# A change to a kernel

A Trainium2 kernel in raw Bass. Each change is traced through the code before it is run; then its result is given, and at the end why.

## The inputs

From the reference program:

~~~python
kernel_name = 'mk_macaron_d1_jaxref_r8_f1ea65'
~~~

The reference program's inputs, by name, type and shape:

~~~text
L0_attn_x: float32 [16, 512, 128]
L0_attn_w_q: float32 [128, 1024]
L0_attn_w_k: float32 [128, 1024]
L0_attn_w_v: float32 [128, 1024]
L0_attn_w_proj: float32 [1024, 128]
L0_attn_b_proj: float32 [128]
L0_attn_ln_gamma: float32 [128]
L0_attn_ln_beta: float32 [128]
L0_ffn_w_gate: float32 [352, 128]
L0_ffn_w_up: float32 [352, 128]
L0_ffn_w_down: float32 [128, 352]
~~~

## The kernel

This version passes the check below. Parts that the changes do not touch are left out, as marked.

~~~python
from contextlib import ExitStack
import concourse.bass as bass
from concourse import mybir
F32 = mybir.dt.float32
F32R = mybir.dt.float32r
ALU = mybir.AluOpType
ACT = mybir.ActivationFunctionType
AX = mybir.AxisListType
B, S, D = 16, 512, 128
NH, HD = 16, 64
PAIRS = NH // 2
NP = B * PAIRS
FF = 352
T = S // 128
# ... lines 15 to 17 left out
FP = 384
FT = FP // 128
# ... lines 20 to 23 left out
class Mem:
    def __init__(self, nc, ctx):
        self.nc, self.ctx = nc, ctx
    def sb(self, name, shape, dt=F32):
        return self.ctx.enter_context(self.nc.sbuf_tensor(name, shape, dt))
    def ps(self, name, shape):
        return self.ctx.enter_context(self.nc.psum_tensor(name, shape, F32))
    def sem(self, name):
        return self.ctx.enter_context(self.nc.semaphore(name))
# ... lines 33 to 36 left out
def there(n, count):
    return not isinstance(n, int) or 0 <= n < count
def wait(eng, sem, count):
    if not isinstance(count, int) or count > 0:
        eng.wait_ge(sem, count)
# ... lines 42 to 44 left out
    max_x, divide_x, magic_x, round_x, rescale_x, turn_x = -5, -4, -4, -3, -2, -1
    gate, up = (0, 1, 2, 3), (4, 5, 6, 8)
    max_h, divide_h, magic_h, round_h, rescale_h = (6, 10), (7, 11), (7, 11), (8, 12), (9, 13)
    turn_h, down, add = (10, 12, 14, 15), 16, 17
    mom, scale, apply, turn_xm, xf, y0, beta = 18, 19, 20, 21, 22, 22, 32
class LastLayer:
    lead = -1
    mom, scale, apply, gamma = 14, 16, 17, 18
    mom_x, scale_x, apply_x = 19, 20, 22
    max_x, divide_x, magic_x, round_x, rescale_x, turn_x = 24, 25, 25, 26, 27, 28
    gate, up = (29, 30, 31, 32), (33, 34, 38, 40)
    max_h, divide_h, magic_h, round_h, rescale_h = (36, 43), (40, 44), (42, 46), (47, 48), (48, 49)
    turn_h, down, add = (49, 50, 51, 52), 54, 55
def batch_at(layer, slot, b, t):
    c = b + layer.lead - slot // 32
    return [c] if slot % 32 == t and 0 <= c < B else []
# ... lines 61 to 64 left out
def half(n):
    return slice(64 * n, 64 * n + 64)
def tiles(ap):
    return ap.rearrange("p (t d) -> p t d", t=T)
def each_tile(ap):
    return ap[:, :].rearrange("p (o d) -> p o d", o=1).broadcast_to([128, T, D])
class Norm:
    def __init__(self, mem, name, eps):
        self.eps = eps
        self.stats = mem.sb(f"{name}_stats", [128, T, 6])
        self.mv = mem.sb(f"{name}_mv", [128, T, 2])
        self.mean = mem.sb(f"{name}_mean", [128, T])
        self.var = mem.sb(f"{name}_var", [128, T])
        self.rstd = mem.sb(f"{name}_rstd", [128, T])
        self.off = mem.sb(f"{name}_off", [128, T])
        self.s_stats = mem.sem(f"{name}_s_stats")
        self.s_mom = mem.sem(f"{name}_s_mom")
        self.s_var = mem.sem(f"{name}_s_var")
        self.s_rstd = mem.sem(f"{name}_s_rstd")
        self.s_off = mem.sem(f"{name}_s_off")
        self.s_out = mem.sem(f"{name}_s_out")
    def moments(self, nc, dve, c, src):
# ... lines 87 to 92 left out
        for t in range(T):
            ins = v.bn_aggr(self.mv[:, t, :], self.stats[:, t, :])
# ... lines 95 to 104 left out
    def apply(self, nc, act, c, dst, src):
        act.wait_ge(self.s_off, c + 1)
        for t in range(T):
            ins = nc.scalar.activation(dst[:, t * D:(t + 1) * D], src[:, t * D:(t + 1) * D], ACT.Identity,
                                       scale=self.rstd[:, t:t + 1], bias=self.off[:, t:t + 1])
        ins.then_inc(self.s_out, 1)
class Quant:
    def __init__(self, mem, name, n):
        self.amax, self.scale, self.tie, self.inv = (
            mem.sb(f"{name}_{k}", [128, n]) for k in ("amax", "scale", "tie", "inv"))
        self.s_amax = mem.sem(f"{name}_s_amax")
        self.s_scales = mem.sem(f"{name}_s_scales")
        self.s_inv = mem.sem(f"{name}_s_inv")
        self.s_scaled = mem.sem(f"{name}_s_scaled")
        self.s_magic = mem.sem(f"{name}_s_magic")
        self.s_added = mem.sem(f"{name}_s_added")
        self.s_grid = mem.sem(f"{name}_s_grid")
        self.s_quant = mem.sem(f"{name}_s_quant")
    def maxima(self, nc, dve, c, val, b):
        v = nc.vector
        v.tensor_reduce(self.amax[:, b], blocks(val), AX.X, ALU.max, apply_absolute_value=True).then_inc(self.s_amax, 1)
        dve.wait_ge(self.s_amax, c + 1)
        v.tensor_scalar(self.tie[:, b], self.amax[:, b], SIXTH_TIE, 1e-12, ALU.mult, ALU.max)
        v.tensor_scalar(self.scale[:, b], self.amax[:, b], -SIXTH, -1e-12, ALU.mult, ALU.min).then_inc(self.s_scales, 1)
        dve.wait_ge(self.s_scales, c + 1)
        v.reciprocal(self.inv[:, b], self.tie[:, b]).then_inc(self.s_inv, 1)
    def divide(self, nc, pool, c, val, b):
        pool.wait_ge(self.s_inv, c + 1)
        nc.gpsimd.tensor_tensor(blocks(val), blocks(val), per_block(self.inv[:, b], b.stop - b.start),
                                ALU.mult).then_inc(self.s_scaled, 1)
    def magics(self, nc, act, c, magic, val):
        act.wait_ge(self.s_scaled, c + 1)
        nc.scalar.activation(magic, val, ACT.Abs, scale=STEPS).then_inc(self.s_magic, 1)
    def round(self, nc, dve, c, magic, val):
        dve.wait_ge(self.s_magic, c + 1)
        nc.vector.scalar_tensor_tensor(val, magic, LEAST, val, ALU.max, ALU.add).then_inc(self.s_added, 1)
        dve.wait_ge(self.s_added, c + 1)
        nc.vector.scalar_tensor_tensor(val, magic, LEAST, val, ALU.max, ALU.subtract).then_inc(self.s_grid, 1)
    def rescale(self, nc, pool, c, val, b):
        pool.wait_ge(self.s_grid, c + 1)
# ... lines 145 to 163 stand in the diff
        self.s_up = mem.sem(f"{name}s_up")
        self.s_h = mem.sem(f"{name}s_h")
        self.s_hT_ps = mem.sem(f"{name}s_hT_ps")
        self.s_hT = mem.sem(f"{name}s_hT")
        self.s_down = mem.sem(f"{name}s_down")
    def apart(self, c):
        return c == self.alone
    def bank(self, c, k):
# ... lines 172 to 179 stand in the diff
        return self.nc.tensor.transpose(dst, src, self.ident[:, :])
    def pe_x(self, pe, c):
        pe.wait_ge(self.qx.s_quant, c + 1)
# ... lines 183 to 197 stand in the diff
        elif k == 0:
# ... lines 199 to 208 stand in the diff
        if k == 0:
            pe.wait_ge(self.s_h, 4 * c + 4)
# ... lines 211 to 213 left out
        for ch in range(FT):
            f0 = min(ch * 128, FF - 128)
            ins = self.nc.tensor.transpose(self.pF[:, ch * 128:(ch + 1) * 128], row[:, f0:f0 + 128], self.ident[:, :])
        ins.then_inc(self.s_hT_ps, 1)
    def pe_down(self, pe, c):
        pe.wait_ge(self.s_hT, 4 * c + 4)
        for t in range(T):
            for ch in range(FT):
                for n in range(2):
                    ins = self.nc.tensor.matmul(self.pF[half(n), t * D:(t + 1) * D],
                                                self.hqT[:, ch, t * 128 + 64 * n:t * 128 + 64 * n + 64],
                                                self.wdT[:, ch, :], start=ch == 0, stop=ch == FT - 1)
# ... lines 226 to 232 stand in the diff
    def act_h(self, act, c, k):
        act.wait_ge(self.s_hT_ps, 4 * c + k + 1)
        self.nc.scalar.activation(self.hqT[:, :, k * 128:(k + 1) * 128],
                                  self.pF[:, 0:FP].rearrange("p (c k) -> p c k", c=FT), ACT.Copy).then_inc(self.s_hT, 1)
# ... lines 237 to 243 stand in the diff
                                            ALU.add, ALU.mult).then_inc(self.s_silu, 1)
    def dve_h(self, dve, c, k):
        dve.wait_ge(self.s_up, 4 * c + k + 1)
        self.nc.vector.scalar_tensor_tensor(self.row(k), self.row(k), 0.5, self.bank(c, k)[:, 0:FF],
                                            ALU.mult, ALU.mult).then_inc(self.s_h, 1)
    def dve_max_x(self, dve, c):
# ... lines 250 to 268 stand in the diff
    out_g = out.rearrange("b (t p) d -> b p t d", p=128)
    KT = S // 128
    GP = 4
    ROUNDS = KT * (NP // GP)
    SCALE = float(HD) ** -0.5
    NW = FT * FP
# ... lines 275 to 278 left out
    def rounds_at(i, s):
        if s == 2:
            return {-1: (0,), 0: (2,)}.get(i, ())
# ... lines 282 to 290 stand in the diff
        neg_half = m.sb("neg_half", [128, T])
# ... lines 292 to 300 stand in the diff
        sel = m.sb("sel", [128, 2, 128], F32R)
        xin = m.sb("xin", [128, T * D])
# ... lines 303 to 318 stand in the diff
        REC = m.sb("REC", [128, 4, 4])
        RC = m.sb("RC", [128, 2, 4, 4], F32R)
        RROW = m.sb("RROW", [128, S], F32R)
        nmax = [m.sb(f"nmax{i}", [128, 2, KT], F32R) for i in range(2)]
        pS = m.ps("pS", [128, 2, S])
# ... lines 324 to 331 stand in the diff
        norm_x1 = Norm(m, "nx1", 1e-5)
        norm_y = Norm(m, "ny", 1e-6)
        norm_x2 = Norm(m, "nx2", 1e-5)
        s_ident = m.sem("s_ident")
        s_const = m.sem("s_const")
# ... lines 337 to 344 stand in the diff
        s_ones = m.sem("s_ones")
        s_x = m.sem("s_x")
# ... lines 347 to 352 stand in the diff
        s_x2 = m.sem("s_x2")
        s_res = m.sem("s_res")
        s_out = m.sem("s_out")
        s_q = m.sem("s_q")
        s_k = m.sem("s_k")
        s_v = m.sem("s_v")
        s_qhi = m.sem("s_qhi")
        s_khi = m.sem("s_khi")
# ... lines 361 to 370 left out
        s_ot = m.sem("s_ot")
# ... lines 372 to 378 left out
        s_rb = m.sem("s_rb")
# ... lines 380 to 385 stand in the diff
                wraw = L.h[:, 0:NW].rearrange("p (k f) -> p k f", k=3)
                sp.dma_start(tiles(xin[:, :]), x_g[0]).then_inc(s_x, 16)
                sp.wait_ge(s_pad, 1)
                for k, w in enumerate((w_gate, w_up)):
                    sp.dma_start(wraw[:, k, 0:256].rearrange("p (t d) -> p t d", t=2),
                                 w[0:256, :].rearrange("(t p) d -> p t d", p=128)).then_inc(s_wraw, 16)
                    sp.dma_start(wraw[0:FF - 256, k, 256:384], w[256:FF, :]).then_inc(s_wraw, 16)
# ... lines 393 to 399 stand in the diff
                sp.wait_ge(s_ones, 5)
                def body(b, p, bpar):
                    i = PAIRS * b + p
                    new = 1 - p % 2
                    if p % 2 == 1 and there(i - 2, NP):
                        sp.wait_ge(s_rlo, i // 2)
# ... lines 406 to 427 left out
            def _(pool):
# ... lines 429 to 442 left out
                def first_ffn(b, t):
# ... lines 444 to 447 left out
                    for c in batch_at(FirstLayer, FirstLayer.scale, b, t):
                        norm_x1.scales(nc, pool, neg_half, c)
# ... lines 450 to 456 stand in the diff
                                        ALU.add).then_inc(s_x1b, 1)
                    for c in batch_at(FirstLayer, FirstLayer.scale_x, b, t):
# ... lines 459 to 466 left out
                def last_ffn(b, t):
# ... lines 468 to 471 left out
                    for c in batch_at(LastLayer, LastLayer.scale, b, t):
                        norm_y.scales(nc, pool, neg_half, c)
# ... lines 474 to 483 stand in the diff
                        L.pool_divide_x(pool, c)
                    for c in batch_at(LastLayer, LastLayer.rescale_x, b, t):
                        L.pool_rescale_x(pool, c)
                def body(b, p, bpar):
                    i = PAIRS * b + p
                    par = p % 2
                    for s in range(KT):
# ... lines 491 to 500 left out
                        if s == 1 and there(i, NP):
                            pool.wait_ge(s_exp, 4 * i + 2)
                            wait(pool, s_l, (i - 3) // 2 + 1)
                            for hd in range(2):
                                ins = g.tensor_tensor(ES[i % 3][:, hd, :], E[0][:, hd, :], E[1][:, hd, :], ALU.add)
                            ins.then_inc(s_add, 1)
                        if s > 1 and there(i, NP):
                            pool.wait_ge(s_exp, 4 * i + s + 1)
                            pool.wait_ge(s_add, 3 * i + s - 1)
                            for hd in range(2):
                                ins = g.tensor_tensor(ES[i % 3][:, hd, :], ES[i % 3][:, hd, :], E[s][:, hd, :], ALU.add)
                            ins.then_inc(s_add, 1)
                steps(pool, body)
# ... lines 514 to 526 stand in the diff
                    for c, k in parts_behind(FirstLayer, FirstLayer.gate, b, t):
                        F.act_tanh(act, c, k)
                    for c, k in parts_behind(FirstLayer, FirstLayer.turn_h, b, t):
# ... lines 530 to 536 stand in the diff
                    for c, k in parts_behind(LastLayer, LastLayer.gate, b, t):
                        L.act_tanh(act, c, k)
                    for c, k in parts_behind(LastLayer, LastLayer.turn_h, b, t):
                        L.act_h(act, c, k)
# ... lines 541 to 549 stand in the diff
                    for c in batch_at(FirstLayer, FirstLayer.magic_x, b, t):
                        if c > 0:
                            F.act_magic_x(act, c)
                def last_ffn(b, t):
# ... lines 554 to 560 stand in the diff
                        L.act_magic_x(act, c)
                def body(b, p, bpar):
                    i = PAIRS * b + p
                    for s in range(KT):
# ... lines 565 to 567 left out
                        if there(i, NP):
                            act.wait_ge(s_scores, 4 * i + s + 1)
                            wait(act, s_pv, 4 * i - 3 + s)
                            wait(act, s_add, 3 * i - 2 + max(s - 1, 0))
# ... lines 572 to 591 stand in the diff
                        last_ffn(b, t)
                steps(act, body)
            @block.vector
            def _(dve):
# ... lines 596 to 602 left out
                for j in range(2):
                    for hd in range(2):
                        r = 2 * j + hd
                        v.tensor_tensor(sel[0:8, j, half(hd)], ident[0:8, r:r + 1].broadcast_to([8, 64]),
                                        ident[0:8, 4 + r:5 + r].broadcast_to([8, 64]), ALU.add).then_inc(s_ones, 1)
                dve.wait_ge(s_x, 16)
                norm_x.moments(nc, dve, 0, xin)
                dve.wait_ge(s_wraw, 96)
# ... lines 611 to 618 stand in the diff
                        if t == 0:
                            wait(dve, s_sh, 32 * (x - 1))
                        v.tensor_reduce(nmax[px % 2][:, :, t:t + 1], pX[:, :, :], AX.X, ALU.max,
                                        negate=True).then_inc(s_max, 1)
                def first_ffn_psum(b, t):
# ... lines 624 to 627 left out
                    for c in batch_at(FirstLayer, FirstLayer.add, b, t):
                        dve.wait_ge(F.s_down, c + 1)
                        v.tensor_tensor(X1[c % 3][:, :], F.pF[:, :], xin[:, :], ALU.add).then_inc(s_x1, 1)
                def last_ffn_psum(b, t):
                    for c, k in parts_behind(LastLayer, LastLayer.gate, b, t):
                        L.dve_silu(dve, c, k)
                    for c, k in parts_behind(LastLayer, LastLayer.up, b, t):
                        L.dve_h(dve, c, k)
                    for c in batch_at(LastLayer, LastLayer.add, b, t):
# ... lines 637 to 642 stand in the diff
                        F.dve_round_h(dve, c, k)
                    for c in batch_at(FirstLayer, FirstLayer.mom, b, t):
# ... lines 645 to 650 left out
                    for c in batch_at(FirstLayer, FirstLayer.max_x, b, t):
                        if c > 0:
                            dve.wait_ge(norm_x.s_out, c + 1)
                            F.dve_max_x(dve, c)
                    for c in batch_at(FirstLayer, FirstLayer.round_x, b, t):
# ... lines 656 to 661 stand in the diff
                        L.dve_round_h(dve, c, k)
                    for c in batch_at(LastLayer, LastLayer.mom, b, t):
                        dve.wait_ge(s_yacc, PAIRS // 2 * (c + 1))
                        norm_y.moments(nc, dve, c, Yacc[c % 2])
# ... lines 666 to 676 stand in the diff
                    for c in batch_at(LastLayer, LastLayer.max_x, b, t):
# ... lines 678 to 681 left out
                def body(b, p, bpar):
                    i = PAIRS * b + p
                    par = p % 2
                    for s in range(KT):
# ... lines 686 to 688 left out
                            v.reciprocal(REC[:, :, :], LC[:, :, :]).then_inc(s_rec, 1)
# ... lines 690 to 696 stand in the diff
                            maxima(i + 1, p + 1, s + 2)
                        else:
# ... lines 699 to 709 stand in the diff
                            dve.wait_ge(s_proj, (i - 3) // 2)
                            dve.wait_ge(s_y0, bo + 1)
                            wait(dve, s_yacc, (i - 5) // 2)
                            v.tensor_tensor(Yacc[yp][:, :], pX[:, 0, :], Yacc[yp][:, :], ALU.add).then_inc(s_yacc, 1)
# ... lines 714 to 717 left out
            def _(pe):
                pe.wait_ge(s_ident, 3)
                pe.wait_ge(L.qh.s_quant, 1)
                for k in range(3):
                    dst = (pO, pM, pX[:, 0, :])[k]
# ... lines 723 to 732 stand in the diff
                    if kt == 0:
                        pe.wait_ge(s_qlo, i + 1)
# ... lines 735 to 741 stand in the diff
                            ins = pe_.matmul(pS[:, hd, :], lhs, qq[half(hd), :], start=n == 0, stop=n == 3)
                    ins.then_inc(s_scores, 1)
                def for_maxima(x, px, t):
                    if there(x, NP):
                        if t == 0:
# ... lines 747 to 753 stand in the diff
                        ins.then_inc(s_xs, 1)
                def times_v(i, p, kt):
                    if there(i, NP):
                        of, j = (p // GP) % 2, p % GP
                        if j == 0:
                            pe.wait_ge(s_va, i + kt + 1)
                        if kt == 0:
                            wait(pe, s_ot, i)
                        if not there(i + 1, NP):
                            pe.wait_ge(s_exp, 4 * i + kt + 1)
                        for hd in range(2):
                            ins = pe_.matmul(pO[half(hd), :], VA[of][:, kt, j * 128 + 64 * hd:j * 128 + 64 * hd + 64],
                                             E[kt][:, hd, :], start=kt == 0, stop=kt == KT - 1)
                        ins.then_inc(s_pv, 1)
                def row_sums(i):
                    pe.wait_ge(s_add, 3 * i)
                    wait(pe, s_norm, min(i - 3, NP))
                    pe.wait_ge(s_klo, min(i + 3, NP))
                    for j in range(2):
                        for hd in range(2):
                            r = 32 * (2 * j + hd)
                            ins = pe_.matmul(pM[r:r + 32, :], ones[:, 0:32], ES[(i - 2 + j) % 3][:, hd, :], start=True, stop=True)
                    ins.then_inc(s_l, 1)
                def project(i, p):
# ... lines 778 to 781 left out
                    for t in range(T):
                        for j in range(2):
                            for n in range(2):
                                ins = pe_.matmul(pX[half(n), 0, t * 128:(t + 1) * 128],
                                                 ON[j][:, t * 128 + 64 * n:t * 128 + 64 * n + 64], wp[:, po + j, :],
                                                 start=j == 0, stop=j == 1)
                    ins.then_inc(s_proj, 1)
                def first_ffn(b, t):
                    for c in batch_at(FirstLayer, FirstLayer.turn_x, b, t):
                        wait(pe, s_xf, c)
                        F.pe_x(pe, c)
# ... lines 793 to 810 stand in the diff
                        wait(pe, s_res, c)
# ... lines 812 to 814 left out
                    for c, k in parts_at(LastLayer, LastLayer.up, b, t):
# ... lines 816 to 826 stand in the diff
                            scores(i, p, s)
                        if s == 3 and there(i - 3, NP):
                            pe.wait_ge(s_rrow, 128 * ((i - 1) // 2))
                            pe.wait_ge(s_lrow, min(i, NP) // 2)
                            pe.wait_ge(s_klo, min(i + 3, NP))
                            wait(pe, s_norm, i - 3)
                            pe_.matmul(pM[:, :], sel[0:64, (i - 3) % 2, :], RROW[0:64, :], start=True, stop=True).then_inc(s_rb, 1)
                        if s < 2:
# ... lines 835 to 865 stand in the diff
                                pe.wait_ge(s_norm, i - 2)
                            elif i == 2:
# ... lines 868 to 876 stand in the diff
        "L0_attn_ln_gamma", "L0_attn_ln_beta", "L0_ffn_w_gate", "L0_ffn_w_up", "L0_ffn_w_down"]
# ... lines 878 to 892 left out
~~~

## The check

Each version is built for the chip and then run in the instruction-level simulator with its race detector on. The run must end, and the outputs must be finite and agree with the reference within bounds. A version can fail by a data race, a semaphore race, a deadlock, NaN or inf, wrong values, a read of memory that it has not written, or a refusal by the build. The simulator fills memory that was never written with NaN and refuses most reads of bytes that still belong to an earlier tile. The race detector takes semaphore waits and drains, with what follows from them, as order. Queue order serves between TensorE's matmuls and transposes, except in the row-tile case below; on another engine it does not order a compute instruction's write after an earlier compute instruction's read, whatever the distance. It also counts as data races, when nothing orders them, two engines on one PSUM bank and 32-partition quadrant, reads included; two matmuls from different row tiles of one tiling mode into one bank and quadrant; and two Pool instructions in which different Q7 cores both read or both write the same 16 partitions, the cores being counted from each operand's start partition. A wait on an engine's compute instruction covers its earlier compute instructions. Most reads of SBUF or PSUM bytes last written under another tensor's name are refused, padding included.

## Change 1, to the kernel above

~~~diff
--- before.py
+++ after.py
@@ -145,19 +145,19 @@
         nc.gpsimd.tensor_tensor(blocks(val), blocks(val), per_block(self.scale[:, b], b.stop - b.start),
                                 ALU.mult).then_inc(self.s_quant, 1)
 class Ffn:
-    def __init__(self, nc, mem, name, ident, wguT, wdT, w0):
-        self.nc, self.ident, self.wguT, self.wdT, self.w0 = nc, ident, wguT, wdT, w0
+    def __init__(self, nc, mem, name, ident, wgu, wdT, w0):
+        self.nc, self.ident, self.wgu, self.wdT, self.w0 = nc, ident, wgu, wdT, w0
         self.xn = mem.sb(f"{name}xn", [128, T * D])
-        self.xm = mem.sb(f"{name}xm", [128, T * D])
-        self.xqT = mem.sb(f"{name}xqT", [128, S])
+        self.xq = [mem.sb(f"{name}xq{k}", [128, S], F32R) for k in ("hi", "lo")]
         self.h = mem.sb(f"{name}h", [128, T * FF])
-        self.mag = mem.sb(f"{name}mag", [128, T * FF])
+        self.mag = mem.sb(f"{name}mag", [128, 2 * FF])
         self.hqT = mem.sb(f"{name}hqT", [128, FT, S])
         self.pF = mem.ps(f"{name}pF", [128, S])
         self.qx = Quant(mem, f"{name}qx", T * XB)
         self.qh = Quant(mem, f"{name}qh", T * HB)
         self.s_xqT_ps = mem.sem(f"{name}s_xqT_ps")
-        self.s_xqT = mem.sem(f"{name}s_xqT")
+        self.s_xhi = mem.sem(f"{name}s_xhi")
+        self.s_xlo = mem.sem(f"{name}s_xlo")
         self.s_gate = mem.sem(f"{name}s_gate")
         self.s_tanh = mem.sem(f"{name}s_tanh")
         self.s_silu = mem.sem(f"{name}s_silu")
@@ -172,8 +172,8 @@
         return self.spare[k] if self.apart(c) else self.pF
     def row(self, k):
         return self.h[:, k * FF:(k + 1) * FF]
-    def part(self, buf, k):
-        return buf[:, 2 * k * FF:2 * (k + 1) * FF]
+    def part(self, k):
+        return self.h[:, 2 * k * FF:2 * (k + 1) * FF]
     def span(self, k):
         return slice(2 * k * HB, 2 * (k + 1) * HB)
     def pe_turn(self, dst, src):
@@ -183,15 +183,18 @@
         for t in range(T):
             ins = self.pe_turn(self.pF[:, t * D:(t + 1) * D], self.xn[:, t * D:(t + 1) * D])
         ins.then_inc(self.s_xqT_ps, 1)
+    def pe_rows(self, c, k, w):
+        rows = slice(k * 128, k * 128 + 128)
+        for n, (x, y) in enumerate(((0, 0), (0, 1), (1, 0))):
+            ins = self.nc.tensor.matmul(self.bank(c, k)[:, 0:FF], self.xq[x][:, rows], self.wgu[y][:, w, :],
+                                        start=n == 0, stop=n == 2)
+        return ins
     def pe_gate(self, pe, c, k):
         if k == 0:
-            pe.wait_ge(self.s_xqT, c + 1)
+            pe.wait_ge(self.s_xlo, c + 1)
         elif not self.apart(c):
             pe.wait_ge(self.s_silu, 4 * c + k)
-        for n in range(2):
-            ins = self.nc.tensor.matmul(self.bank(c, k)[half(n), 0:FF], self.xqT[:, k * 128 + 64 * n:k * 128 + 64 * n + 64],
-                                        self.wguT[:, 0, 0:FF], start=True, stop=True)
-        ins.then_inc(self.s_gate, 1)
+        self.pe_rows(c, k, 0).then_inc(self.s_gate, 1)
     def pe_up(self, pe, c, k):
         if self.apart(c):
             pe.wait_ge(self.s_silu, 4 * c + k + 1)
@@ -199,10 +202,7 @@
             pe.wait_ge(self.s_silu, 4 * c + 4)
         else:
             pe.wait_ge(self.s_h, 4 * c + k)
-        for n in range(2):
-            ins = self.nc.tensor.matmul(self.bank(c, k)[half(n), 0:FF], self.xqT[:, k * 128 + 64 * n:k * 128 + 64 * n + 64],
-                                        self.wguT[:, 1, 0:FF], start=True, stop=True)
-        ins.then_inc(self.s_up, 1)
+        self.pe_rows(c, k, 1).then_inc(self.s_up, 1)
     def pe_h(self, pe, c, k):
         if k % 2 == 0:
             pe.wait_ge(self.qh.s_quant, 2 * c + k // 2 + self.w0 + 1)
@@ -226,7 +226,7 @@
         ins.then_inc(self.s_down, 1)
     def act_x(self, act, c):
         act.wait_ge(self.s_xqT_ps, c + 1)
-        self.nc.scalar.activation(self.xqT[:, :], self.pF[:, :], ACT.Copy).then_inc(self.s_xqT, 1)
+        self.nc.scalar.activation(self.xq[0][:, :], self.pF[:, :], ACT.Copy).then_inc(self.s_xhi, 1)
     def act_tanh(self, act, c, k):
         act.wait_ge(self.s_gate, 4 * c + k + 1)
         self.nc.scalar.activation(self.row(k), self.bank(c, k)[:, 0:FF], ACT.Tanh, scale=0.5).then_inc(self.s_tanh, 1)
@@ -237,7 +237,11 @@
     def act_magic_x(self, act, c):
         self.qx.magics(self.nc, act, c, self.mag[:, 0:T * D], self.xn[:, :])
     def act_magic_h(self, act, c, k):
-        self.qh.magics(self.nc, act, 2 * c + k + self.w0, self.part(self.mag, k), self.part(self.h, k))
+        self.qh.magics(self.nc, act, 2 * c + k + self.w0, self.mag[:, :], self.part(k))
+    def dve_x(self, dve, c):
+        dve.wait_ge(self.s_xhi, c + 1)
+        self.nc.vector.tensor_tensor(self.xq[1][:, :], self.pF[:, :], self.xq[0][:, :].bitcast(F32),
+                                     ALU.subtract).then_inc(self.s_xlo, 1)
     def dve_silu(self, dve, c, k):
         dve.wait_ge(self.s_tanh, 4 * c + k + 1)
         self.nc.vector.scalar_tensor_tensor(self.row(k), self.row(k), 1.0, self.bank(c, k)[:, 0:FF],
@@ -250,19 +254,19 @@
         self.qx.maxima(self.nc, dve, c, self.xn[:, :], slice(0, T * XB))
     def dve_max_h(self, dve, c, k):
         dve.wait_ge(self.s_h, 4 * c + 2 * k + 2)
-        self.qh.maxima(self.nc, dve, 2 * c + k + self.w0, self.part(self.h, k), self.span(k))
+        self.qh.maxima(self.nc, dve, 2 * c + k + self.w0, self.part(k), self.span(k))
     def dve_round_x(self, dve, c):
         self.qx.round(self.nc, dve, c, self.mag[:, 0:T * D], self.xn[:, :])
     def dve_round_h(self, dve, c, k):
-        self.qh.round(self.nc, dve, 2 * c + k + self.w0, self.part(self.mag, k), self.part(self.h, k))
+        self.qh.round(self.nc, dve, 2 * c + k + self.w0, self.mag[:, :], self.part(k))
     def pool_divide_x(self, pool, c):
         self.qx.divide(self.nc, pool, c, self.xn[:, :], slice(0, T * XB))
     def pool_divide_h(self, pool, c, k):
-        self.qh.divide(self.nc, pool, 2 * c + k + self.w0, self.part(self.h, k), self.span(k))
+        self.qh.divide(self.nc, pool, 2 * c + k + self.w0, self.part(k), self.span(k))
     def pool_rescale_x(self, pool, c):
         self.qx.rescale(self.nc, pool, c, self.xn[:, :], slice(0, T * XB))
     def pool_rescale_h(self, pool, c, k):
-        self.qh.rescale(self.nc, pool, 2 * c + k + self.w0, self.part(self.h, k), self.span(k))
+        self.qh.rescale(self.nc, pool, 2 * c + k + self.w0, self.part(k), self.span(k))
 def make_program(nc, x_in, w_q, w_k, w_v, w_proj, b_proj, gamma_in, beta_in, w_gate, w_up, w_down, out):
     v, a, g, pe_ = nc.vector, nc.scalar, nc.gpsimd, nc.tensor
     x_g = x_in.rearrange("b (t p) d -> b p t d", p=128)
@@ -282,9 +286,9 @@
         if s == 3:
             return (1,) if i == -1 else (i + 3,) if 0 <= i < ROUNDS - 3 else ()
         return ()
-    def round_place(i, p, bpar, r):
+    def round_place(p, r):
         k = r if r < 4 else p + 3
-        return k % 4, (k // 4) % 2, (bpar if k < 8 else 1 - bpar) if k >= 3 else 0
+        return k % 4, (k // 4) % 2
     with ExitStack() as scope:
         m = Mem(nc, scope)
         ident = m.sb("ident", [128, 128])
@@ -292,9 +296,9 @@
         gamma = m.sb("gamma", [128, D])
         beta = m.sb("beta", [128, D])
         bproj = m.sb("bproj", [128, D])
-        wguT = m.sb("wguT", [128, 2, FP])
+        wgu = [m.sb(f"wgu{k}", [128, 2, FF], F32R) for k in ("hi", "lo")]
         wdT = m.sb("wdT", [128, FT, D])
-        w_raw = m.sb("w_raw", [128, 3, NH * HD])
+        W = [m.sb(f"W{k}", [128, 3, NH * HD], F32R) for k in ("hi", "lo")]
         wp = m.sb("wp", [128, PAIRS, D])
         ones = m.sb("ones", [128, 128])
         onesr = m.sb("onesr", [128, 128], F32R)
@@ -303,16 +307,16 @@
         X1 = [m.sb(f"X1{i}", [128, T * D]) for i in range(3)]
         Yacc = [m.sb(f"Yacc{i}", [128, T * D]) for i in range(2)]
         X2 = [m.sb(f"X2{i}", [128, T * D]) for i in range(2)]
-        xf = [m.sb(f"xf{i}", [128, S]) for i in range(2)]
-        QH = [m.sb(f"QH{i}", [128, S], F32R) for i in range(4)]
-        QL = [m.sb(f"QL{i}", [128, S], F32R) for i in range(4)]
-        KH = [m.sb(f"KH{i}", [128, S], F32R) for i in range(4)]
-        KL = [m.sb(f"KL{i}", [128, S], F32R) for i in range(4)]
+        xf = [m.sb(f"xf{k}", [128, S], F32R) for k in ("hi", "lo")]
+        QH = [m.sb(f"QH{i}", [128, S], F32R) for i in range(3)]
+        QL = [m.sb(f"QL{i}", [128, S], F32R) for i in range(3)]
+        KH = [m.sb(f"KH{i}", [128, S], F32R) for i in range(3)]
+        KL = [m.sb(f"KL{i}", [128, S], F32R) for i in range(3)]
         SH = [m.sb(f"SH{i}", [128, S], F32R) for i in range(2)]
         VA = [m.sb(f"VA{i}", [128, KT, S]) for i in range(2)]
         E = [m.sb(f"E{kt}", [128, 2, S]) for kt in range(KT)]
         ES = [m.sb(f"ES{i}", [128, 2, S]) for i in range(3)]
-        OT = [m.sb(f"OT{i}", [128, S]) for i in range(4)]
+        OT = [m.sb(f"OT{i}", [128, S]) for i in range(3)]
         ON = [m.sb(f"ON{i}", [128, S]) for i in range(2)]
         LROW = m.sb("LROW", [128, S])
         LC = m.sb("LC", [128, 4, 4])
@@ -324,8 +328,8 @@
         pX = m.ps("pX", [128, 2, S])
         pO = m.ps("pO", [128, S])
         pM = m.ps("pM", [128, S])
-        F = Ffn(nc, m, "F", ident, wguT, wdT, 0)
-        L = Ffn(nc, m, "L", ident, wguT, wdT, 1)
+        F = Ffn(nc, m, "F", ident, wgu, wdT, 0)
+        L = Ffn(nc, m, "L", ident, wgu, wdT, 1)
         F.spare, F.alone = (F.pF, pO, pM, pS[:, 0, :]), 0
         L.spare, L.alone = (L.pF, pO, pM, pS[:, 0, :]), B - 1
         norm_x = Norm(m, "nx", 1e-5)
@@ -337,8 +341,11 @@
         s_wraw = m.sem("s_wraw")
         s_raw = m.sem("s_raw")
         s_pad = m.sem("s_pad")
+        s_whi = m.sem("s_whi")
+        s_wlo = m.sem("s_wlo")
         s_wT_ps = m.sem("s_wT_ps")
         s_wT = m.sem("s_wT")
+        s_wTlo = m.sem("s_wTlo")
         s_wp = m.sem("s_wp")
         s_one = m.sem("s_one")
         s_zero = m.sem("s_zero")
@@ -347,6 +354,7 @@
         s_x1 = m.sem("s_x1")
         s_x1b = m.sem("s_x1b")
         s_xmT_ps = m.sem("s_xmT_ps")
+        s_xfhi = m.sem("s_xfhi")
         s_xf = m.sem("s_xf")
         s_y0 = m.sem("s_y0")
         s_gam = m.sem("s_gam")
@@ -380,6 +388,8 @@
         s_norm = m.sem("s_norm")
         s_proj = m.sem("s_proj")
         s_yacc = m.sem("s_yacc")
+        raw = [E[k][:, :, :].rearrange("p h n -> p (h n)") for k in range(3)]
+        wmag = VA[0][:, :, :].rearrange("p t n -> p (t n)")[:, 0:NW]
         with nc.Block() as block:
             @block.sync
             def _(sp):
@@ -393,7 +403,7 @@
                 sp.dma_start(wraw[:, 2, 0:256], w_down[:, 0:256]).then_inc(s_wraw, 16)
                 sp.dma_start(wraw[:, 2, 256 + FP - FF:FP], w_down[:, 256:FF]).then_inc(s_wraw, 16)
                 for k, w in enumerate((w_q, w_k, w_v)):
-                    sp.dma_start(w_raw[:, k, :], w).then_inc(s_raw, 16)
+                    sp.dma_start(raw[k], w).then_inc(s_raw, 16)
                 sp.dma_start(wp[:, :, :], w_proj.rearrange("(j p) d -> p j d", p=128)).then_inc(s_wp, 16)
                 for dst, src in ((gamma, gamma_in), (beta, beta_in), (bproj, b_proj)):
                     sp.dma_start(dst[:, :], src.rearrange("(a d) -> a d", a=1).broadcast_to([128, D])).then_inc(s_const, 16)
@@ -450,7 +460,7 @@
                     for c in batch_at(FirstLayer, FirstLayer.y0, b, t):
                         pool.wait_ge(norm_x1.s_out, c + 1)
                         wait(pool, norm_y.s_out, c - 1)
-                        g.tensor_tensor(tiles(Yacc[c % 2][:, :]), tiles(F.xm[:, :]), each_tile(bproj),
+                        g.tensor_tensor(tiles(Yacc[c % 2][:, :]), tiles(F.xn[:, :]), each_tile(bproj),
                                         ALU.add).then_inc(s_y0, 1)
                     for c in batch_at(FirstLayer, FirstLayer.beta, b, t):
                         g.tensor_tensor(tiles(X1[c % 3][:, :]), tiles(X1[c % 3][:, :]), each_tile(beta),
@@ -474,10 +484,10 @@
                     for c in batch_at(LastLayer, LastLayer.gamma, b, t):
                         if c < B - 1:
                             pool.wait_ge(norm_y.s_out, c + 1)
-                            g.tensor_tensor(tiles(L.xm[:, :]), tiles(L.xm[:, :]), each_tile(gamma), ALU.mult).then_inc(s_gam, 1)
+                            g.tensor_tensor(tiles(L.xn[:, :]), tiles(L.xn[:, :]), each_tile(gamma), ALU.mult).then_inc(s_gam, 1)
                             pool.wait_ge(s_gam, c + 1)
                             wait(pool, s_out, 16 * (c - 1))
-                            g.tensor_tensor(X2[c % 2][:, :], L.xm[:, :], X1[c % 3][:, :], ALU.add).then_inc(s_x2, 1)
+                            g.tensor_tensor(X2[c % 2][:, :], L.xn[:, :], X1[c % 3][:, :], ALU.add).then_inc(s_x2, 1)
                     for c in batch_at(LastLayer, LastLayer.scale_x, b, t):
                         norm_x2.scales(nc, pool, neg_half, c)
                     for c in batch_at(LastLayer, LastLayer.divide_x, b, t):
@@ -514,13 +524,15 @@
             @block.scalar
             def _(act):
                 norm_x.apply(nc, act, 0, F.xn, xin)
-                L.qh.magics(nc, act, 0, L.mag[:, 0:NW], L.h[:, 0:NW])
+                L.qh.magics(nc, act, 0, wmag, L.h[:, 0:NW])
                 F.act_magic_x(act, 0)
                 for k in range(3):
                     act.wait_ge(s_wT_ps, k + 1)
                     src = (pO, pM, pX[:, 0, :])[k]
-                    dst = wguT[:, k, :] if k < 2 else wdT[:, :, :].rearrange("p t d -> p (t d)")
-                    a.activation(dst, src[:, 0:FP], ACT.Copy, scale=1.0 if k < 2 else 0.5).then_inc(s_wT, 1)
+                    if k < 2:
+                        a.activation(wgu[0][:, k, :], src[:, 0:FF], ACT.Copy).then_inc(s_wT, 1)
+                    else:
+                        a.activation(wdT[:, :, :].rearrange("p t d -> p (t d)"), src[:, 0:FP], ACT.Copy, scale=0.5).then_inc(s_wT, 1)
                 def first_ffn_psum(b, t):
                     for c in batch_at(FirstLayer, FirstLayer.turn_x + 1, b, t):
                         F.act_x(act, c)
@@ -530,7 +542,7 @@
                         F.act_h(act, c, k)
                     for c in batch_at(FirstLayer, FirstLayer.xf, b, t):
                         act.wait_ge(s_xmT_ps, c + 1)
-                        a.activation(xf[c % 2][:, :], F.pF[:, :], ACT.Copy).then_inc(s_xf, 1)
+                        a.activation(xf[0][:, :], F.pF[:, :], ACT.Copy).then_inc(s_xfhi, 1)
                 def last_ffn_psum(b, t):
                     for c in batch_at(LastLayer, LastLayer.turn_x + 1, b, t):
                         L.act_x(act, c)
@@ -541,9 +553,14 @@
                 def first_ffn(b, t):
                     for c, k in parts_at(FirstLayer, FirstLayer.magic_h, b, t):
                         F.act_magic_h(act, c, k)
+                    for c in batch_at(FirstLayer, FirstLayer.down, b, t):
+                        if c == 0:
+                            act.wait_ge(s_raw, 48)
+                            for k in range(3):
+                                a.activation(W[0][:, k, :], raw[k], ACT.Copy).then_inc(s_whi, 1)
                     for c in batch_at(FirstLayer, FirstLayer.apply, b, t):
                         wait(act, s_y0, c)
-                        norm_x1.apply(nc, act, c, F.xm, X1[c % 3])
+                        norm_x1.apply(nc, act, c, F.xn, X1[c % 3])
                     for c in batch_at(FirstLayer, FirstLayer.apply_x, b, t):
                         if c > 0:
                             norm_x.apply(nc, act, c, F.xn, xin)
@@ -554,7 +571,7 @@
                     for c, k in parts_at(LastLayer, LastLayer.magic_h, b, t):
                         L.act_magic_h(act, c, k)
                     for c in batch_at(LastLayer, LastLayer.apply, b, t):
-                        norm_y.apply(nc, act, c, L.xm, Yacc[c % 2])
+                        norm_y.apply(nc, act, c, L.xn, Yacc[c % 2])
                     for c in batch_at(LastLayer, LastLayer.apply_x, b, t):
                         norm_x2.apply(nc, act, c, L.xn, X2[c % 2])
                     for c in batch_at(LastLayer, LastLayer.magic_x, b, t):
@@ -572,20 +589,20 @@
                             a.activation(E[s][:, :, :], pS[:, :, :], ACT.Exp).then_inc(s_exp, 1)
                         if s == 0 and there(i - 1, NP):
                             act.wait_ge(s_pv, 4 * i)
-                            wait(act, s_norm, i - 4)
-                            a.activation(OT[(p - 1) % 4][:, :], pO[:, :], ACT.Copy).then_inc(s_ot, 1)
+                            wait(act, s_norm, i - 3)
+                            a.activation(OT[(i - 1) % 3][:, :], pO[:, :], ACT.Copy).then_inc(s_ot, 1)
                         if s == 0 and there(i + 2, NP):
                             act.wait_ge(s_q, i + 3)
-                            a.activation(QH[(p + 2) % 4][:, :], pM[:, :], ACT.Copy, scale=SCALE).then_inc(s_qhi, 1)
+                            a.activation(QH[(i + 2) % 3][:, :], pM[:, :], ACT.Copy, scale=SCALE).then_inc(s_qhi, 1)
                         if s == 1 and there(i + 2, NP):
                             act.wait_ge(s_k, i + 3)
-                            a.activation(KH[(p + 2) % 4][:, :], pM[:, :], ACT.Copy).then_inc(s_khi, 1)
+                            a.activation(KH[(i + 2) % 3][:, :], pM[:, :], ACT.Copy).then_inc(s_khi, 1)
                         if s == 2 and p % 2 == 0 and there(i - 1, NP):
                             act.wait_ge(s_l, i // 2)
                             wait(act, s_lc, 64 * (i // 2 - 1))
                             a.activation(LROW[:, :], pM[:, :], ACT.Copy).then_inc(s_lrow, 1)
                         for r in rounds_at(i, s):
-                            kt, of, _ = round_place(i, p, bpar, r)
+                            kt, of = round_place(p, r)
                             act.wait_ge(s_v, r + 1)
                             a.activation(VA[of][:, kt, :], pM[:, :], ACT.Copy).then_inc(s_va, 1)
                         first_ffn(b, t)
@@ -611,8 +628,12 @@
                 L.qh.maxima(nc, dve, 0, L.h[:, 0:NW], slice(0, NW // BLK))
                 dve.wait_ge(norm_x.s_out, 1)
                 F.dve_max_x(dve, 0)
-                L.qh.round(nc, dve, 0, L.mag[:, 0:NW], L.h[:, 0:NW])
+                L.qh.round(nc, dve, 0, wmag, L.h[:, 0:NW])
                 F.dve_round_x(dve, 0)
+                for k in range(2):
+                    dve.wait_ge(s_wT, k + 1)
+                    v.tensor_tensor(wgu[1][:, k, :], (pO, pM)[k][:, 0:FF], wgu[0][:, k, :].bitcast(F32),
+                                    ALU.subtract).then_inc(s_wTlo, 1)
                 def maxima(x, px, t):
                     if there(x, NP):
                         dve.wait_ge(s_xs, 4 * x + t + 1)
@@ -637,6 +658,16 @@
                         dve.wait_ge(L.s_down, c + 1)
                         v.tensor_tensor(X2[c % 2][:, :], L.pF[:, :], X2[c % 2][:, :], ALU.add).then_inc(s_res, 1)
                 def first_ffn(b, t):
+                    for c in batch_at(FirstLayer, FirstLayer.turn_x + 1, b, t):
+                        F.dve_x(dve, c)
+                    for c in batch_at(FirstLayer, FirstLayer.xf, b, t):
+                        dve.wait_ge(s_xfhi, c + 1)
+                        v.tensor_tensor(xf[1][:, :], F.pF[:, :], xf[0][:, :].bitcast(F32), ALU.subtract).then_inc(s_xf, 1)
+                    for c in batch_at(FirstLayer, FirstLayer.down, b, t):
+                        if c == 0:
+                            for k in range(3):
+                                dve.wait_ge(s_whi, k + 1)
+                                v.tensor_tensor(W[1][:, k, :], raw[k], W[0][:, k, :].bitcast(F32), ALU.subtract).then_inc(s_wlo, 1)
                     for c, k in parts_at(FirstLayer, FirstLayer.max_h, b, t):
                         F.dve_max_h(dve, c, k)
                     for c, k in parts_at(FirstLayer, FirstLayer.round_h, b, t):
@@ -656,6 +687,8 @@
                         if c > 0:
                             F.dve_round_x(dve, c)
                 def last_ffn(b, t):
+                    for c in batch_at(LastLayer, LastLayer.turn_x + 1, b, t):
+                        L.dve_x(dve, c)
                     for c, k in parts_at(LastLayer, LastLayer.max_h, b, t):
                         L.dve_max_h(dve, c, k)
                     for c, k in parts_at(LastLayer, LastLayer.round_h, b, t):
@@ -666,11 +699,11 @@
                     for c in batch_at(LastLayer, LastLayer.gamma, b, t):
                         if c == B - 1:
                             dve.wait_ge(norm_y.s_out, c + 1)
-                            v.tensor_tensor(tiles(L.xm[:, :]), tiles(L.xm[:, :]), each_tile(gamma), ALU.mult).then_inc(s_gam, 1)
+                            v.tensor_tensor(tiles(L.xn[:, :]), tiles(L.xn[:, :]), each_tile(gamma), ALU.mult).then_inc(s_gam, 1)
                             dve.wait_ge(s_gam, c + 1)
                             dve.wait_ge(s_x1b, c + 1)
                             wait(dve, s_out, 16 * (c - 1))
-                            v.tensor_tensor(X2[c % 2][:, :], L.xm[:, :], X1[c % 3][:, :], ALU.add).then_inc(s_x2, 1)
+                            v.tensor_tensor(X2[c % 2][:, :], L.xn[:, :], X1[c % 3][:, :], ALU.add).then_inc(s_x2, 1)
                     for c in batch_at(LastLayer, LastLayer.mom_x, b, t):
                         dve.wait_ge(s_x2, c + 1)
                         norm_x2.moments(nc, dve, c, X2[c % 2])
@@ -690,7 +723,7 @@
                         if s == 3 and there(i - 3, NP):
                             dve.wait_ge(s_rb, i - 2)
                             wait(dve, s_proj, (i - 3) // 2)
-                            v.tensor_tensor(ON[(p - 3) % 2][:, :], OT[(p - 3) % 4][:, :], pM[:, :], ALU.mult).then_inc(s_norm, 1)
+                            v.tensor_tensor(ON[(p - 3) % 2][:, :], OT[(i - 3) % 3][:, :], pM[:, :], ALU.mult).then_inc(s_norm, 1)
                         first_ffn_psum(b, t)
                         last_ffn_psum(b, t)
                         if s < 2:
@@ -699,11 +732,11 @@
                             maxima(i + 2, p, s - 2)
                         if s == 0 and there(i + 2, NP):
                             dve.wait_ge(s_qhi, i + 3)
-                            v.scalar_tensor_tensor(QL[(p + 2) % 4][:, :], pM[:, :], SCALE, QH[(p + 2) % 4][:, :].bitcast(F32),
+                            v.scalar_tensor_tensor(QL[(i + 2) % 3][:, :], pM[:, :], SCALE, QH[(i + 2) % 3][:, :].bitcast(F32),
                                                    ALU.mult, ALU.subtract).then_inc(s_qlo, 1)
                         if s == 1 and there(i + 2, NP):
                             dve.wait_ge(s_khi, i + 3)
-                            v.scalar_tensor_tensor(KL[(p + 2) % 4][:, :], pM[:, :], 1.0, KH[(p + 2) % 4][:, :].bitcast(F32),
+                            v.scalar_tensor_tensor(KL[(i + 2) % 3][:, :], pM[:, :], 1.0, KH[(i + 2) % 3][:, :].bitcast(F32),
                                                    ALU.mult, ALU.subtract).then_inc(s_klo, 1)
                         if s == 1 and p % 2 == 1 and there(i - 4, NP):
                             bo, yp = (b, bpar) if p >= 4 else (b - 1, 1 - bpar)
@@ -723,10 +756,9 @@
                     for ch in range(FT):
                         ins = F.pe_turn(dst[:, ch * 128:(ch + 1) * 128], L.h[:, k * FP + ch * 128:k * FP + (ch + 1) * 128])
                     ins.then_inc(s_wT_ps, 1)
-                def per_head(k, p, x):
-                    for hd in range(2):
-                        ins = pe_.matmul(pM[half(hd), :], w_raw[:, k, p * 128 + 64 * hd:p * 128 + 64 * hd + 64], x,
-                                         start=True, stop=True)
+                def both_heads(k, p):
+                    for n, (w, x) in enumerate(((0, 0), (0, 1), (1, 0))):
+                        ins = pe_.matmul(pM[:, :], W[w][:, k, p * 128:p * 128 + 128], xf[x][:, :], start=n == 0, stop=n == 2)
                     return ins
                 def scores(i, p, kt):
                     cols = slice(kt * 128, kt * 128 + 128)
@@ -735,7 +767,7 @@
                         pe.wait_ge(s_klo, i + 1)
                         pe.wait_ge(s_sh, 32 * (i + 1))
                     wait(pe, s_exp, 4 * i + kt)
-                    f = p % 4
+                    f = i % 3
                     for n, (kk, qq) in enumerate(((KH[f], QH[f]), (KH[f], QL[f]), (KL[f], QH[f]), (onesr, SH[p % 2]))):
                         for hd in range(2):
                             lhs = kk[half(hd), :] if n == 3 else kk[half(hd), cols]
@@ -747,7 +779,7 @@
                             pe.wait_ge(s_khi, x + 1)
                             wait(pe, s_yacc, (x - 5) // 2)
                         wait(pe, s_max, 4 * x + t)
-                        f = px % 4
+                        f = x % 3
                         for hd in range(2):
                             ins = pe_.matmul(pX[:, hd, :], QH[f][half(hd), :].rearrange("p (q t) -> p t q", t=KT)[:, t, :], KH[f][half(hd), :],
                                              start=True, stop=True)
@@ -793,18 +825,17 @@
                     for c, k in parts_at(FirstLayer, FirstLayer.gate, b, t):
                         if c == 0 and k == 0:
                             pe.wait_ge(s_wT, 3)
+                            pe.wait_ge(s_wTlo, 2)
                         F.pe_gate(pe, c, k)
                     for c, k in parts_at(FirstLayer, FirstLayer.up, b, t):
                         F.pe_up(pe, c, k)
                     for c, k in parts_at(FirstLayer, FirstLayer.turn_h, b, t):
                         F.pe_h(pe, c, k)
-                    for c in batch_at(FirstLayer, FirstLayer.down, b, t):
-                        F.pe_down(pe, c)
                     for c in batch_at(FirstLayer, FirstLayer.turn_xm, b, t):
                         pe.wait_ge(norm_x1.s_out, c + 1)
                         pe.wait_ge(s_x1, c + 1)
                         for n in range(T):
-                            ins = F.pe_turn(F.pF[:, n * D:(n + 1) * D], F.xm[:, n * D:(n + 1) * D])
+                            ins = F.pe_turn(F.pF[:, n * D:(n + 1) * D], F.xn[:, n * D:(n + 1) * D])
                         ins.then_inc(s_xmT_ps, 1)
                 def last_ffn(b, t):
                     for c in batch_at(LastLayer, LastLayer.turn_x, b, t):
@@ -816,11 +847,13 @@
                         L.pe_up(pe, c, k)
                     for c, k in parts_at(LastLayer, LastLayer.turn_h, b, t):
                         L.pe_h(pe, c, k)
+                def downs(b, t):
+                    for c in batch_at(FirstLayer, FirstLayer.down, b, t):
+                        F.pe_down(pe, c)
                     for c in batch_at(LastLayer, LastLayer.down, b, t):
                         L.pe_down(pe, c)
                 def body(b, p, bpar):
                     i = PAIRS * b + p
-                    x = xf[bpar if p + 2 < PAIRS else 1 - bpar][:, :]
                     p2 = (p + 2) % PAIRS
                     for s in range(KT):
                         if there(i, NP):
@@ -835,31 +868,36 @@
                             for_maxima(i + 1, p + 1, s + 2)
                         else:
                             for_maxima(i + 2, p + 2, s - 2)
+                        projects = s == 1 and p % 2 == 1 and there(i - 4, NP)
                         if s == 0:
                             times_v(i - 1, (p - 1) % PAIRS, KT - 1)
-                        else:
+                        elif not projects:
                             times_v(i, p, s - 1)
+                        if s == 2 and p % 2 == 0 and there(i - 1, NP):
+                            row_sums(i)
+                        if not projects:
+                            downs(b, 4 * p + s)
                         if s == 0 and there(i + 2, NP):
                             if p == 6:
                                 pe.wait_ge(s_xf, b + 2)
                             if i == -2:
-                                pe.wait_ge(s_raw, 48)
+                                pe.wait_ge(s_wlo, 3)
                                 pe.wait_ge(s_wp, 16)
                                 pe.wait_ge(s_ones, 5)
                                 pe.wait_ge(s_one, 1)
                             wait(pe, s_va, min(i + 3, ROUNDS) if i > 0 else 2 if i == 0 else 0)
-                            per_head(0, p2, x).then_inc(s_q, 1)
+                            both_heads(0, p2).then_inc(s_q, 1)
                         if s == 1 and there(i + 2, NP):
                             pe.wait_ge(s_qlo, i + 3)
-                            per_head(1, p2, x).then_inc(s_k, 1)
+                            both_heads(1, p2).then_inc(s_k, 1)
                         first_ffn(b, 4 * p + s)
                         last_ffn(b, 4 * p + s)
-                        if s == 1 and p % 2 == 1 and there(i - 4, NP):
+                        if projects:
+                            times_v(i, p, s - 1)
                             project(i, p)
-                        if s == 2 and p % 2 == 0 and there(i - 1, NP):
-                            row_sums(i)
+                            downs(b, 4 * p + s)
                         for r in rounds_at(i, s):
-                            kt, of, xb = round_place(i, p, bpar, r)
+                            kt, of = round_place(p, r)
                             pe.wait_ge(s_klo, min(i + 3, NP))
                             wait(pe, s_va, r)
                             if there(i - 3, NP):
@@ -868,9 +906,9 @@
                                 pe.wait_ge(s_lrow, 1)
                             if p == 5:
                                 pe.wait_ge(s_xf, b + 2)
-                            for n in range(2):
-                                ins = pe_.matmul(pM[half(n), :], xf[xb][:, kt * 128 + 64 * n:kt * 128 + 64 * n + 64],
-                                                 w_raw[:, 2, of * S:of * S + S], start=True, stop=True)
+                            for n, (x, w) in enumerate(((0, 0), (0, 1), (1, 0))):
+                                ins = pe_.matmul(pM[:, :], xf[x][:, kt * 128:kt * 128 + 128],
+                                                 W[w][:, 2, of * S:of * S + S], start=n == 0, stop=n == 2)
                             ins.then_inc(s_v, 1)
                 steps(pe, body)
 _INS = ["L0_attn_x", "L0_attn_w_q", "L0_attn_w_k", "L0_attn_w_v", "L0_attn_w_proj", "L0_attn_b_proj",
~~~

### Trace

1. Hunks in order.
- Ffn init: drops `xm` and `xqT`; adds `xq` hi/lo in F32R; cuts `mag` from `T * FF` to `2 * FF`; `s_xqT` becomes `s_xhi`, `s_xlo`.
- `part(k)` now indexes only `h`.
- `pe_rows`: three full-width matmuls per gate or up block into `bank(c, k)`.
- `act_x`, `dve_x`: hi on ScalarE, lo on VectorE, both from `pF`.
- `act_magic_h`, `dve_round_h`: the magic operand is `self.mag[:, :]` for both k.
- `round_place` loses its buffer index; QH, QL, KH, KL and OT go from 4 to 3 buffers, indexed by i; `xf` becomes one hi/lo pair.
- `w_raw` goes; `raw` aliases E[0..2], `wmag` aliases VA[0]; W hi/lo come with `s_whi`, `s_wlo`; wgu hi/lo with `s_wT`, `s_wTlo`.
- `F.xm`, `L.xm` users move to `F.xn`, `L.xn`.
- PE: `both_heads`, `downs`, the `projects` ordering, and an earlier `row_sums`.

2. `xq`. `act_x` copies `pF` to `xq[0]` and increments `s_xhi`; `dve_x` waits for c+1, reads `pF` and `xq[0]`, and writes `xq[1]`. `pe_gate` at k=0 waits for `s_xlo` at c+1, which covers both halves and both reads of `pF`. The next write of `xq[0]` waits for `s_xqT_ps`, a PE instruction after the earlier gate and up matmuls. Operands are F32R on both sides, in SBUF, into one bank of 352 columns.

3. Does the smaller `mag` still hold both h parts? A part is 2*352 = 704 columns, exactly `2 * FF`, and the x use takes 512. The size fits, but the two parts now share the bytes, so part 1's magic write must come after part 0's round has read.

First layer: `max_h` (6, 10), `magic_h` (7, 11), `round_h` (8, 12). Part 0's round is issued on VectorE at slot 8, and part 1's maxima at slot 10, ending in `self.s_inv`. Pool's divide at slot 11 waits for that, and `magics` waits for the divide through `act.wait_ge(self.s_scaled, c + 1)`. Waiting on the later VectorE instruction covers both round instructions, so F is ordered.

4. Last layer: `max_h = (36, 43)`, `divide_h = (40, 44)`, `magic_h = (42, 46)`, `round_h = (47, 48)`. Here part 1's magic stands at slot 46 and part 0's round at slot 47. Take c = 0, w0 = 1.
- Slot 42: ScalarE writes L.mag for part 0; `s_magic` reaches 2.
- Slot 43: VectorE does part 1's maxima; `s_inv` reaches 3.
- Slot 44: Pool divides part 1; `s_scaled` reaches 3.
- Slot 46: ScalarE waits for `s_scaled` >= 3, then overwrites L.mag[:, 0:704].
- Slot 47: VectorE waits for `s_magic` >= 2, already met at slot 42, and reads `magic` twice.

The chain into slot 46 comes from VectorE's slot 43, before the round at 47. Before the change the parts lay at 0:704 and 704:1408, so this order was harmless.

5. Could another wait order these two? For LastLayer with lead -1, slot 46 is t=14 (p=3, s=2) and slot 47 is t=15 (p=3, s=3). ScalarE at t=14 issues Exp for s=2 ahead of `last_ffn`, so the magic follows that Exp. Toward VectorE at t=15 the printed chains run through `s_rb` and `s_xs`. PE's `scores` at s=3 waits for `s_exp` at 4*i+3, the Exp issued before the magic; `for_maxima(i + 2, ...)` waits for `s_khi`, an s=1 copy. The `s_rb` matmul's waits (`s_rrow`, `s_lrow`, `s_klo`, `s_norm`) reach no ScalarE instruction after the magic either. No printed wait gives VectorE the completion of part 1's magic before part 0's round, and none holds the magic back until the round is done. The lines for `parts_at` and a few body lines are left out; the slot tables and printed calls still give this issue order. The Trainium architecture page states that engines run in parallel and synchronise only through semaphores. This is an unordered write against reads of the same 704 columns. If the write lands first, part 0 is also rounded with part 1's magic, so values suffer too.

6. `xf` single pair. For batch b+1, ScalarE writes `xf[0]` at slot 22 (p=5, s=2) after `s_xmT_ps`. PE issues those transposes at slot 21, after `both_heads(1, p2)` at p=5, s=1, the last batch-b user; the last batch-b V round is at p=4, s=3. Readers at p=5, s=3 and p=6 wait for `s_xf` at b+2. The single pair holds.

7. `F.xn` shared by both norms. `norm_x1.apply` at slot 20 follows `act_x`, which waited for the transposes of the earlier contents. The transposes at 21 are waited for by ScalarE at slot 22. Pool's y0 read at 22 precedes `norm_x.scales` for the next batch; that body is partly left out, so which engine increments `s_off` is not visible, though `scales` is called with Pool. `L.xn` has the same shape, with gamma at 18 and `apply_x` at 22. No fault is visible.

8. Three-deep rings. OT[(i-1)%3] last held i-4, normalised at iteration i-1 with `s_norm` = i-3, the printed wait. QH and QL [(i+2)%3] held i-1; the write waits for `s_q` at i+3, after PE's last reads for i-1. KH is the same through `s_k`.

9. Aliases. `raw` and `wmag` are views of E and VA, so names match. `pe.wait_ge(s_wlo, 3)` at i=-2 covers VectorE's reads of `raw` and its earlier reads of `wmag`; later writes of E and VA follow from PE work after that wait. `pO` and `pM`, read for wgu lo, are protected by `s_wTlo` before the spare banks are used.

10. `downs` before `both_heads`: at t=16 F's down needs `s_hT` of part 3, which hangs on no later PE instruction in the printed lines. ScalarE's call position is left out, so this stays a minor deadlock doubt.

11. Forecast: the shared `L.mag` is the decisive fault, present for each batch on every schedule as an unordered pair. A data race is expected first, with wrong values as the runner-up since the same overwrite corrupts part 0.

Verdict before the run: it fails with a data race (chance of passing: 4 in 100).

### Result

The version deadlocked.

~~~text
DeadlockException: Deadlock detected!
simulate(): machine quiescent with 21 timeline(s) still parked — deadlock:
  Core 0: PE waits for DVE, DVE waits for PE.
  Core 0: PE is stuck at I-15391 (Matmult, kernel.py:189): Ls_xlo (Sem145) is 0 and must be >= 1. DVE I-9225 (TensorTensor, kernel.py:243) would add 1, but comes 4 instructions after I-9218, where DVE is stuck; 15 more instructions would add to it.
  Core 0: DVE is stuck at I-9218 (EventSemaphore, just before kernel.py:746): s_proj (Sem228) is 5 and must be >= 6. PE I-15415 (Matmult, kernel.py:817) would add 1, but comes 21 instructions after I-15391, where PE is stuck; 58 more instructions would add to it.
  Core 0: ACT is stuck at I-4610 (Activation, kernel.py:232): Ls_g
~~~

## Trying a fix

`PE` stands in `pe_gate` on `Ls_xlo`, 0 of 1. `DVE` stands on `s_proj`, 5 of 6. The wait `(i - 3) // 2` equals 6 at odd p for i = 15, so b = 1, p = 7, s = 1, slot 29. There `LastLayer.gate` begins batch 0 and `LastLayer.turn_x + 1` is also 29. Change 1 put `L.dve_x` in VectorE's `last_ffn`, four instructions behind the Yacc wait, while PE issues `last_ffn` before `project`. Each waits for the other. The ACT line is cut. The lo half must precede the Yacc wait; `last_ffn_psum` stands there, and PE's order stays. `F.dve_x` at slot 0 meets no projection wait. Steps 3 and 4 show a second fault: `L.mag` part 1 is written at 46, part 0 rounded at 47. Round it at 43 and make the magic wait for `s_grid`.

~~~diff
--- before.py
+++ after.py
@@ -54,5 +54,5 @@
     max_x, divide_x, magic_x, round_x, rescale_x, turn_x = 24, 25, 25, 26, 27, 28
     gate, up = (29, 30, 31, 32), (33, 34, 38, 40)
-    max_h, divide_h, magic_h, round_h, rescale_h = (36, 43), (40, 44), (42, 46), (47, 48), (48, 49)
+    max_h, divide_h, magic_h, round_h, rescale_h = (36, 43), (40, 44), (42, 46), (43, 48), (48, 49)
     turn_h, down, add = (49, 50, 51, 52), 54, 55
 def batch_at(layer, slot, b, t):
@@ -238,4 +238,5 @@
         self.qx.magics(self.nc, act, c, self.mag[:, 0:T * D], self.xn[:, :])
     def act_magic_h(self, act, c, k):
+        wait(act, self.qh.s_grid, 2 * c + k + self.w0)
         self.qh.magics(self.nc, act, 2 * c + k + self.w0, self.mag[:, :], self.part(k))
     def dve_x(self, dve, c):
@@ -651,4 +652,6 @@
                         v.tensor_tensor(X1[c % 3][:, :], F.pF[:, :], xin[:, :], ALU.add).then_inc(s_x1, 1)
                 def last_ffn_psum(b, t):
+                    for c in batch_at(LastLayer, LastLayer.turn_x + 1, b, t):
+                        L.dve_x(dve, c)
                     for c, k in parts_behind(LastLayer, LastLayer.gate, b, t):
                         L.dve_silu(dve, c, k)
@@ -688,6 +691,4 @@
                             F.dve_round_x(dve, c)
                 def last_ffn(b, t):
-                    for c in batch_at(LastLayer, LastLayer.turn_x + 1, b, t):
-                        L.dve_x(dve, c)
                     for c, k in parts_at(LastLayer, LastLayer.max_h, b, t):
                         L.dve_max_h(dve, c, k)
~~~

At slot 29 VectorE waits only for ScalarE's copy, which needs PE's slot 28, so both can reach `project`. The new `s_grid` count is 2 for batch 0, part 1: the weights' round and part 0's round at slot 43, ahead of ScalarE's slot 46, so no cycle should follow. The left-out call order on ScalarE and a race in the shared `xn` or the three-deep rings remain the main risks; passing is likelier than not. Chance of passing: 72 in 100.

The patched version passed the check.

The pass confirms that placing `L.dve_x` in `last_ffn_psum` removes the cycle; the patched version was not run on a chip. The patch cures the printed faults. It gives up the later slot of part 0's round. For part 0 and layer F the `s_grid` wait repeats order already there. Rounding part 0 at slot 42 would likely have served without it; neither mag hunk was tested alone. VectorE's call order rested on left-out lines. At slot 29 VectorE also waits for `s_xs` and `s_khi`, not only for the copy behind `dve_x`; PE issues `for_maxima` and `both_heads`, which these need, ahead of its gate.

## Why change 1 failed

The deciding rule is that a queue issued in order cannot supply an increment that stands behind a wait it has yet to pass. It comes from the code and the message, and the Trainium skill's debugging-hangs page agrees: unsatisfiable semaphore waits hang a kernel. Before the change, `act_x` on ScalarE raised `s_xqT`, so the gate at slot 29 needed nothing that stands behind VectorE's `s_proj` wait.

VectorE's queue is strict FIFO and matmuls start in program order, so a chip would hang too.

The race on `L.mag` was never run alone. Its rule is that two parts may share bytes only when the second write waits for the last read of the first. Separate columns protected them before the change.

The trace in hindsight. Step 2 is right about the data order but stopped short. It left `pe.wait_ge(self.s_xlo, c + 1)` there because the wait covers both halves, without asking what VectorE must finish before it reaches `dve_x`. Step 10 looked for a deadlock only at `downs` for layer F, not at slot 29, though step 1 had listed the `projects` ordering.

Laying `turn_x + 1` = 29 beside `s == 1 and p % 2 == 1` shows that `dve_x` and the `s_proj` wait share an iteration, and that PE's gate precedes `project`. The position of VectorE's `last_ffn` call is not printed; the message's instruction order settles it.

Steps 3 and 4 recount correctly, and step 5 finds no printed wait that orders the pair. For c=0 those slots fall in b=2, after the stop in b=1, so this second fault was not reached. It is likely real. The patched version orders the pair and passes, but no run had the first fault mended and this one left in. Step 11 was wrong to rank it first and to forecast a data race.

To carry over. When a change moves a semaphore's producer to another engine's queue, list the waits that precede it in that queue, in the same iteration and before. Check that none needs, directly or through another engine, an instruction standing behind the consumer on the consumer's own queue.
